# A change to a kernel

A Trainium2 kernel in raw Bass. Each change is traced through the code before it is run; then its result is given, and at the end why.

## The inputs

From the reference program:

~~~python
kernel_name = 'mk_hybrid_d1_jaxref_r8_3fbc50'
~~~

The reference program's inputs, by name, type and shape:

~~~text
L0_attn_a_x: float32 [1, 2048, 128]
L0_attn_a_Wq: float32 [128, 128]
L0_attn_a_bq: float32 [128]
L0_attn_a_Wk: float32 [128, 128]
L0_attn_a_bk: float32 [128]
L0_attn_a_Wv: float32 [128, 128]
L0_attn_a_bv: float32 [128]
L0_attn_a_Wo: float32 [128, 128]
L0_attn_a_bo: float32 [128]
L0_attn_b_g_ln: float32 [128]
L0_attn_b_Wq: float32 [128, 128]
L0_attn_b_Wkv: float32 [128, 256]
L0_attn_b_Wo: float32 [128, 128]
L0_ffn_q_w: float32 [1024, 128]
L0_ffn_k_w: float32 [1024, 128]
L0_ffn_v_w: float32 [64, 128, 128]
L0_ffn_o_w: float32 [64, 128, 128]
L0_ffn_sel_v_w: float32 [64, 128]
L0_ffn_sel_o_w: float32 [64, 128]
L0_ffn_route_scale: float32 [1]
~~~

## The kernel

This version passes the check below. Parts that the changes do not touch are left out, as marked.

~~~python
from contextlib import ExitStack
import math
import concourse.bass as bass
from concourse import mybir
F32 = mybir.dt.float32
F16 = mybir.dt.float16
BF16 = mybir.dt.bfloat16
ALU = mybir.AluOpType
ACT = mybir.ActivationFunctionType
AX = mybir.AxisListType
P = 128
T = 2048
NT = T // P
BLK = 512
NB = T // BLK
TPB = BLK // P
EPS = 1e-5
HA = 16
DA = P // HA
SCALE_A = DA ** -0.5
ROWS = 32
GROUPS = P // ROWS
HF = 8
EX = 8
SCALE_F = P ** -0.5
QUADS = HF * EX // 4
G_X = 64.0
G_W = 1024.0
G_Y = 128.0
G_C = 256.0
G_S = G_X * G_Y
ONE_K = 2048.0
G_M = G_S / ONE_K
SLOTS_C = 5
AHEAD_C = 4
LOG_P = 8 * math.log(2.0)
def hybrid_program(nc, x_in, Wq, bq, Wk, bk, Wv, bv, Wo, bo, g_ln, Wbq, Wbkv, Wbo,
                   q_w, k_w, v_w, o_w, sel_v_w, sel_o_w, route_scale, out):
    with ExitStack() as ctx:
        def sem(name):
            return ctx.enter_context(nc.semaphore(name))
        def sb(name, shape, dt=F32, stack=ctx):
            return stack.enter_context(nc.sbuf_tensor(name, shape, dt))
# ... lines 44 to 53 left out
        rs_col = sb("rs_col", [P, 1])
# ... lines 55 to 71 left out
            def sa(name, shape, dt=F32):
                return sb(name, shape, dt, a)
# ... lines 74 to 94 left out
        with ExitStack() as a:
            def sf(name, shape, dt=F32):
                return sb(name, shape, dt, a)
            x_hi = sf("x_hi", [P, T], F16)
            x_lo = sf("x_lo", [P, T], F16)
            xk_hi = sf("xk_hi", [P, T], F16)
            xk_lo = sf("xk_lo", [P, T], F16)
            gates = sf("gates", [P, NT, P])
            gp = xn
            gt = sf("gt", [P, 2, NT, P // 2])
            g1 = sf("g1", [P, 2, NT * HF])
            tie = sf("tie", [P, EX])
            y_hi = sf("y_hi", [P, NB, BLK], F16)
            y_lo = sf("y_lo", [P, NB, BLK], F16)
            mx = sf("mx", [P, TPB, NB])
            negm = sf("negm", [P, TPB])
            shift = sf("shift", [P, TPB], F16)
# ... lines 112 to 124 left out
            def sc(name, shape, dt=F32):
                return sb(name, shape, dt, a)
# ... lines 127 to 142 left out
        B = [ctx.enter_context(nc.psum_tensor(f"bank{i}", [P, BLK], F32)) for i in range(8)]
        ds = bass.ds
        def quarter(i):
            return i >> 2 if isinstance(i, int) else (i >> 2).with_bounds(min_val=i.min_val >> 2, max_val=i.max_val >> 2)
# ... lines 147 to 171 left out
        def top_half(x):
            return x.bitcast(BF16)[:, 1::2]
# ... lines 174 to 186 left out
            v.tensor_tensor(lnv[:, 3, :], lnv[:, 2, :], lnv[:, 2, :], ALU.mult).then_inc(s["chain"], 1)
            v.wait_ge(s["chain"], 5 * k + 2)
            v.tensor_tensor(lnv[:, 4, :], lnv[:, 3, :], lnv[:, 0, :], ALU.mult).then_inc(s["chain"], 1)
            v.wait_ge(s["chain"], 5 * k + 3)
            v.tensor_scalar(lnv[:, 3, :], lnv[:, 4, :], -0.5, 1.5, ALU.mult, ALU.add).then_inc(s["chain"], 1)
            v.wait_ge(s["chain"], 5 * k + 4)
            v.tensor_tensor(lnv[:, 5, :], lnv[:, 3, :], lnv[:, 2, :], ALU.mult).then_inc(s["chain"], 1)
# ... lines 194 to 197 left out
        def norm_scalar(a, k):
            a.wait_ge(ln_s["var"], k + 1)
            a.activation(lnv[:, 1, :], lnv[:, 0, :], ACT.Sqrt).then_inc(ln_s["root"], 1)
# ... lines 201 to 368 left out
        def expert_parts(n):
            h = n // 2
            return (x[:, h * EX:(h + 1) * EX, :].rearrange("p a b -> p (a b)")
                    for x in ((vw_hi, vw_lo), (ow_hi, ow_lo))[n % 2])
        def experts_scalar(a, n0, n1):
            for n in range(n0, n1):
                hi, _ = expert_parts(n)
                a.wait_ge(ld_e[n % 4], 16 * (n // 4 + 1))
                a.activation(stage[:, n % 4, :], stage[:, n % 4, :], ACT.Copy, scale=G_W).then_inc(e_up, 1)
                a.wait_ge(e_up, n + 1)
                a.activation(hi, stage[:, n % 4, :], ACT.Copy).then_inc(e_hi, 1)
        def experts_pool(g):
            for n in range(2 * HF):
                hi, lo = expert_parts(n)
                g.wait_ge(e_hi, n + 1)
                g.tensor_tensor(lo, stage[:, n % 4, :], hi, ALU.subtract).then_inc(e_lo, 1)
# ... lines 385 to 442 left out
        NI = HF * NB
        EXTRA_MX = (5, 7, 11)
        MX_AT = [[] for _ in range(NT)]
        for u in range(NT):
            MX_AT[[k for k in range(13) for _ in range(1 + (k in EXTRA_MX))][u]].append(u)
        MX_BANK = [7 if u in [x[1] for x in MX_AT if len(x) > 1] else 4 for u in range(NT)]
        MX_LAST = [max([w for w in range(u) if MX_BANK[w] == MX_BANK[u]], default=None) for u in range(NT)]
        def first_units():
            steps = []
            for kt in range(NT):
                steps.append([(0, kt + 2, q) for q in range(2) if kt + 2 < NT])
                if kt >= 8:
                    steps[-1].append((1, (kt - 8) // 2, kt % 2))
            return steps
        HEAD_START = [(0, t, q) for t in range(2) for q in range(2)]
        FIRST = first_units()
        FIRST_DONE = [(h, t) for h, t, q in HEAD_START + [u for st in FIRST for u in st] if q == 1]
        def parts(i):
            lo, hi = (i, i) if isinstance(i, int) else (i.min_val, i.max_val)
            return dict(att=hi < NI, mx=hi + 1 < NI, y=hi + 2 < NI, v=hi < NI - NB, o=lo >= 1)
        def f_mx(i):
            return parts(i)["mx"]
        def unit_base(i):
            if isinstance(i, int) and i == 0:
                return 2 * NT
            lo = i if isinstance(i, int) else i.min_val
            if lo < NI - NB:
                return i * 16 + (2 * NT + 8 - 16)
            return i * 8 + (2 * NT + 8 - 16 + 8 * (NI - NB))
        def over_iterations(eng, body):
            body(0)
            body(1)
            with eng.Fori(2, NI - NB) as i:
                body(i)
            with eng.Fori(NI - NB, NI - 2) as i:
                body(i)
            body(NI - 2)
            body(NI - 1)
            body(NI)
        def switch_tensor(pe, k):
            s = f_s[k]
            def queries(j):
                h, b = quarter(j), j & 3
                xs = [x[:, ds(b * BLK, BLK)] for x in (x_hi, x_lo)]
                pe.matmul(B[7][:, :], m_hi[:, h, :], xs[0], start=True, stop=False)
                pe.matmul(B[7][:, :], m_hi[:, h, :], xs[1], start=False, stop=False)
                pe.matmul(B[7][:, :], m_lo[:, h, :], xs[0], start=False, stop=True).then_inc(s["y_ps"], 1)
            def max_unit(j, u, bank, ready=None):
                t, kb = u // NB, u % NB
                if u == 0:
                    pe.wait_ge(s["y_hi"], j + 1)
                if ready is not None:
                    pe.wait_ge(s["mx"], ready)
                pe.matmul(B[bank][:, :], y_hi[:, j & 3, t * P:(t + 1) * P], xk_hi[:, kb * BLK:(kb + 1) * BLK],
                          start=True, stop=True).then_inc(s["mx_ps"], 1)
            def shift_rows(j):
                pe.wait_ge(s["shift"], j + 1)
                for t in range(TPB):
                    mm = pe.matmul(B[7][0:1, t * P:(t + 1) * P], shift[:, t:t + 1], ident16[:, :],
                                   start=True, stop=True)
                mm.then_inc(s["sh_ps"], 1)
            def scores(j, kt):
                if kt == 0:
                    pe.wait_ge(s["row"], j + 1)
                    pe.wait_ge(s["y_lo"], j + 1)
                if not (isinstance(j, int) and 16 * j + kt < 2):
                    pe.wait_ge(s["p"], j * 16 + (kt - 1))
                o, ks, b = B[kt % 2][:, :], slice(kt * P, (kt + 1) * P), j & 3
                pe.matmul(o, xk_hi[:, ks], y_hi[:, b, :], start=True, stop=False)
                pe.matmul(o, xk_hi[:, ks], y_lo[:, b, :], start=False, stop=False)
                pe.matmul(o, xk_lo[:, ks], y_hi[:, b, :], start=False, stop=True).then_inc(s["st_ps"], 1)
# ... lines 514 to 534 left out
            def unit(n, par, parts3, w_hi, w_lo, first):
                if not first:
                    pe.wait_ge(s["gated"], n * 4 - 4)
                hi, lo = parts3
                o = B[5 + par][:, :]
                wh, wl = (w.rearrange("p a b -> p (a b)") for w in (w_hi, w_lo))
                pe.matmul(o, hi, wh, start=True, stop=False)
                pe.matmul(o, hi, wl, start=False, stop=False)
                pe.matmul(o, lo, wh, start=False, stop=True).then_inc(s["vo_ps"], 1)
            def v_unit(n, par, h, t, q, first=False):
                ts = ds(t * P, P)
                ws = ds(h * EX + 4 * q, 4)
                unit(n, par, (x_hi[:, ts], x_lo[:, ts]), vw_hi[:, ws, :], vw_lo[:, ws, :], first)
            def o_unit(n, par, h, t, q):
                ts = slice(t * P, (t + 1) * P)
                ws = ds(h * EX + 4 * q, 4)
                unit(n, par, (cT[:, 0, ts], cT[:, 1, ts]), ow_hi[:, ws, :], ow_lo[:, ws, :], False)
            def turn_context(i):
                if parts(i)["att"]:
                    pe.wait_ge(s["row"], i + 1)
                pe.wait_ge(s["c_hi"], i)
                pe.wait_ge(s["c_lo"], i)
                turned = B[7][:, :].bitcast(F16)
                for w in range(2):
                    for t in range(TPB):
                        mm = pe.transpose(turned[:, w * BLK + t * P:w * BLK + (t + 1) * P],
                                          c16[:, w, t, :], ident16[:, :])
                mm.then_inc(s["ct_ps"], 1)
            def max_at(i, kt, second):
                if not f_mx(i) or len(MX_AT[kt]) <= second:
                    return
                u = MX_AT[kt][second]
                if u == 0 or MX_BANK[u] == 4:
                    ready = i * 16 + (17 + MX_LAST[u]) if u else i * 16 + 16
                else:
                    f = parts(i)
                    if kt < 8 and f["o"]:
                        pe.wait_ge(s["ct"], i)
                    elif kt > 8 and f["y"]:
                        pe.wait_ge(s["y_lo"], i + 3)
                    ready = None if MX_LAST[u] is None else i * 16 + (17 + MX_LAST[u])
                max_unit(i + 1, u, MX_BANK[u], ready)
            def body(i):
                f = parts(i)
                first = isinstance(i, int) and i == 0
                ub = unit_base(i)
                n0 = len(HEAD_START)
                for kt in range(NT):
                    if first:
                        if kt == 8 and k == 0:
                            pe.wait_ge(e_lo, 2 * HF)
                        for h, t, q in FIRST[kt]:
                            v_unit(n0, n0 % 2, h, t, q)
                            n0 += 1
                    elif f["v"] and kt < 8:
                        v_unit(ub + kt, kt % 2, quarter(i) + 1, (i & 3) * TPB + kt // 2, kt % 2)
                    max_at(i, kt, 0)
                    if f["o"] and kt == 3:
                        turn_context(i)
                    if f["o"] and kt >= 8:
                        if kt == 8:
                            pe.wait_ge(s["ct"], i)
                        j = i - 1
                        m = kt - 8
                        o_unit(ub + (8 if f["v"] else 0) + m, m % 2, quarter(j), m // 2, m % 2)
                    if f["y"] and kt == 8:
                        pe.wait_ge(s["mx"], i * 16 + (17 + MX_AT[7][1]))
                        queries(i + 2)
                    if f["mx"] and kt == 13:
                        pe.wait_ge(s["mx"], i * 16 + 32)
                        shift_rows(i + 1)
                    if f["att"]:
                        context(i, kt)
                        max_at(i, kt, 1)
                        if kt < NT - 2:
                            scores(i, kt + 2)
                        elif f["mx"]:
                            scores(i + 1, kt + 2 - NT)
# ... lines 613 to 642 left out
        def first_parts(kt, v_part):
            done = 2 + sum(q == 1 for st in FIRST[:kt] for _, _, q in st)
            for h, t, q in FIRST[kt]:
                if q == 1:
                    v_part(h, t, done % TPB, done)
                    done += 1
# ... lines 649 to 660 left out
            def queries(j):
                a.wait_ge(s["y_ps"], j + 1)
                a.activation(y_hi[:, j & 3, :], B[7][:, :], ACT.Copy,
                             scale=G_Y / (G_X * G_W)).then_inc(s["y_hi"], 1)
            def row(j):
                a.wait_ge(s["sh_ps"], j + 1)
                a.activation(y_hi[0:1, j & 3, :], B[7][0:1, :], ACT.Copy).then_inc(s["row"], 1)
            def exps(j, kt):
                n = j * 16 + kt
                a.wait_ge(s["st_ps"], n + 1)
                early = isinstance(j, int) and j == 0
                if not (early and kt < 4):
                    a.wait_ge(s["pv_ps"], n - 3)
                a.activation(p32[:, kt % 4, :], B[kt % 2][:, :], ACT.Exp,
                             scale=1.0 / G_S).then_inc(s["p"], 1)
            def v_part(h, t, tt, n):
                a.wait_ge(s["vsum"], n + 1)
                a.activation(v_hi[:, h & 1, t, 0:P], v32[:, tt, :], ACT.Copy).then_inc(s["v_hi"], 1)
            def body(i):
                f = parts(i)
                for kt in range(NT):
                    if f["att"] and kt == NT - 1:
                        a.wait_ge(s["pv_ps"], i * 16 + 16)
                        if f["o"]:
                            a.wait_ge(s["c32"], i)
                        for t in range(2):
                            a.activation(c_raw[:, 2 * t:2 * t + 2, :].rearrange("p a b -> p (a b)"),
                                         B[2 + t][:, 0:2 * (P + 1)], ACT.Copy).then_inc(s["c_raw"], 1)
                    if f["mx"] and kt == 13:
                        row(i + 1)
                    if f["att"]:
                        if kt < NT - 2:
                            exps(i, kt + 2)
                        elif f["mx"]:
                            exps(i + 1, kt + 2 - NT)
                    if f["o"] and kt == 1:
                        a.wait_ge(s["c32"], i)
                        a.activation(c16[:, 0, :, :].rearrange("p a b -> p (a b)"),
                                     c32[:, :, :].rearrange("p a b -> p (a b)"), ACT.Copy).then_inc(s["c_hi"], 1)
                    if f["o"] and kt == 4:
                        a.wait_ge(s["ct_ps"], i)
                        a.activation(cT[:, :, :].rearrange("p a b -> p (a b)"),
                                     B[7][:, :].bitcast(F16), ACT.Copy).then_inc(s["ct"], 1)
                    if isinstance(i, int) and i == 0:
                        first_parts(kt, v_part)
                    elif f["v"] and kt in (2, 4, 6, 8):
                        tt = kt // 2 - 1
                        v_part(quarter(i) + 1, (i & 3) * TPB + tt, tt, i * TPB + (NT + tt))
                    if f["y"] and kt == 8:
                        queries(i + 2)
# ... lines 711 to 723 left out
            def p_part(j, kt):
                g.wait_ge(s["p"], j * 16 + (kt + 1))
                if not (isinstance(j, int) and j == 0 and kt < 4):
                    g.wait_ge(s["pv_ps"], j * 16 + (kt - 3))
                g.tensor_tensor(p_lo[:, kt % 4, :], p32[:, kt % 4, :], top_half(p32[:, kt % 4, :]),
                                ALU.subtract).then_inc(s["p_lo"], 1)
            def v_part(h, t, tt, n):
                g.wait_ge(s["v_hi"], n + 1)
                g.tensor_tensor(v_lo[:, h & 1, t, :], v32[:, tt, :], v_hi[:, h & 1, t, 0:P],
                                ALU.subtract).then_inc(s["v_lo"], 1)
            def body(i):
                f = parts(i)
                for kt in range(NT):
                    if f["att"]:
                        if kt < NT - 2:
                            p_part(i, kt + 2)
                        elif f["mx"]:
                            p_part(i + 1, kt + 2 - NT)
                    if isinstance(i, int) and i == 0:
                        first_parts(kt, v_part)
                    elif f["v"] and kt in (3, 5, 7, 9):
                        tt = kt // 2 - 1
                        v_part(quarter(i) + 1, (i & 3) * TPB + tt, tt, i * TPB + (NT + tt))
# ... lines 747 to 754 left out
        def switch_vector(v, k):
# ... lines 756 to 759 left out
            for b in range(NB):
                bs = slice(b * BLK, (b + 1) * BLK)
                v.wait_ge(s["x_hi"], b + 1)
                v.scalar_tensor_tensor(x_lo[:, bs], B[b][:, :], G_X, x_hi[:, bs],
                                       ALU.mult, ALU.subtract).then_inc(s["x_lo"], 1)
            v.wait_ge(s["x_lo"], NB)
            v.tensor_copy(xk_hi[:, :], x_hi[:, :]).then_inc(s["xk"], 1)
            v.tensor_copy(xk_lo[:, :], x_lo[:, :]).then_inc(s["xk"], 1)
            v.memset(v_hi[:, :, :, P:P + 1], G_X / G_C).then_inc(s["ones"], 1)
            for e in range(EX):
                v.memset(tie[:, e:e + 1], float(EX - e)).then_inc(s["choice"], 1)
            chain = [EX]
            def link(ins):
                ins.then_inc(s["choice"], 1)
                chain[0] += 1
                v.wait_ge(s["choice"], chain[0])
            def queries(j):
                v.wait_ge(s["y_hi"], j + 1)
                v.scalar_tensor_tensor(y_lo[:, j & 3, :], B[7][:, :], G_Y / (G_X * G_W), y_hi[:, j & 3, :],
                                       ALU.mult, ALU.subtract).then_inc(s["y_lo"], 1)
            def max_unit(j, u, bank):
                v.wait_ge(s["mx_ps"], j * 16 + (u + 1))
                v.tensor_reduce(mx[:, u // NB, u % NB:u % NB + 1], B[bank][:, :], AX.X,
                                ALU.max).then_inc(s["mx"], 1)
            def shift_of(j):
                v.wait_ge(s["mx"], j * 16 + 16)
                v.tensor_reduce(negm[:, :], mx[:, :, :], AX.X, ALU.max, negate=True).then_inc(s["negm"], 1)
                v.wait_ge(s["negm"], j + 1)
                v.tensor_scalar(shift[:, :], negm[:, :], G_M / G_S, G_M * LOG_P,
                                ALU.mult, ALU.add).then_inc(s["shift"], 1)
            def choose(half, h0, h1, gain):
                nh = h1 - h0
                cs = slice(half * 64 + h0 * EX, half * 64 + h1 * EX)
                prob = gp[:, :, cs]
                g_out = gates[:, :, cs]
                four = lambda x: x.rearrange("p t (h e) -> p t h e", e=EX)
                one = lambda n: g1[:, n, 0:NT * nh]
                over = lambda n: one(n).rearrange("p (t h a) -> p t h a", h=nh, a=1).broadcast_to([P, NT, nh, EX])
                ties = tie[:, :].rearrange("p (a b e) -> p a b e", a=1, b=1).broadcast_to([P, NT, nh, EX])
                A, C = gt[:, 0, :, 0:nh * EX], gt[:, 1, :, 0:nh * EX]
                link(v.tensor_reduce(one(0), four(prob), AX.X, ALU.max))
                link(v.tensor_tensor(four(A), four(prob), over(0), ALU.is_equal))
                link(v.tensor_tensor(four(C), four(A), ties, ALU.mult))
                link(v.tensor_reduce(one(1), four(C), AX.X, ALU.max))
                link(v.tensor_tensor(four(A), four(C), over(1), ALU.is_equal))
                link(v.scalar_tensor_tensor(C, A, -4.0, prob, ALU.mult, ALU.add))
                link(v.tensor_reduce(one(0), four(C), AX.X, ALU.max))
                link(v.tensor_tensor(four(g_out), four(C), over(0), ALU.is_equal))
                link(v.tensor_tensor(four(C), four(g_out), ties, ALU.mult))
                link(v.tensor_reduce(one(1), four(C), AX.X, ALU.max))
                link(v.tensor_tensor(four(g_out), four(C), over(1), ALU.is_equal))
                link(v.tensor_tensor(C, A, g_out, ALU.add))
                link(v.tensor_tensor(A, C, prob, ALU.mult))
                link(v.tensor_reduce(one(0), four(A), AX.X, ALU.add))
                link(v.tensor_scalar(one(1), one(0), 1e-9, None, ALU.max))
                link(v.reciprocal(one(0), one(1)))
                link(v.tensor_scalar(one(1), one(0), rs_col[:, 0:1], gain, ALU.mult, ALU.mult))
                link(v.tensor_tensor(four(g_out), four(A), over(1), ALU.mult))
            def gate_unit(n, par, tile, col, q, even, odd):
                v.wait_ge(s["vo_ps"], n + 1)
                for r in range(4):
                    acc = (even, odd)[r % 2]
                    ps = B[5 + par][:, r * P:(r + 1) * P]
                    gate = gates[:, tile, ds(col + r, 1)]
                    fresh = q == 0 and r < 2 and (acc is odd or even is not odd and fresh_even[0])
                    if fresh:
                        v.tensor_scalar(acc, ps, gate, None, ALU.mult).then_inc(s["gated"], 1)
                    else:
                        if not (q == 0 and r < 2):
                            v.wait_ge(s["gated"], n * 4 + (r - 1))
                        v.scalar_tensor_tensor(acc, ps, gate, acc, ALU.mult, ALU.add).then_inc(s["gated"], 1)
                if q == 1:
                    v.wait_ge(s["gated"], n * 4 + 4)
            fresh_even = [True]
            def v_gates(n, par, h, t, tt, q, first):
                fresh_even[0] = True
                gate_unit(n, par, t, h * EX + 4 * q, q, va[:, tt, 0, :], va[:, tt, 1, :])
                if q == 1:
                    if first is not None:
                        v.wait_ge(s["v_lo"], first)
                    v.tensor_tensor(v32[:, tt, :], va[:, tt, 0, :], va[:, tt, 1, :], ALU.add).then_inc(s["vsum"], 1)
            def o_gates(n, par, h, t, tt, q):
                fresh_even[0] = False
                xr = x_res[:, t, :]
                gate_unit(n, par, t, P // 2 + h * EX + 4 * q, q, xr, o_b[:, tt % 2, :])
                if q == 1:
                    v.tensor_tensor(xr, xr, o_b[:, tt % 2, :], ALU.add).then_inc(s["res"], 1)
            def max_at(i, kt, second):
                if f_mx(i) and len(MX_AT[kt]) > second:
                    u = MX_AT[kt][second]
                    max_unit(i + 1, u, MX_BANK[u])
            v_gain, o_gain = G_X / (G_X * G_W), 1.0 / (G_C * G_W)
            def body(i):
                f = parts(i)
                first = isinstance(i, int) and i == 0
                ub = unit_base(i)
                n0 = len(HEAD_START)
                done = n0 // 2
                j = i - 1
                if isinstance(i, int) and i == 1:
                    choose(0, 2, HF, v_gain)
                for kt in range(NT):
                    if first:
                        for h, t, q in FIRST[kt]:
                            slot = FIRST_DONE.index((h, t))
                            v_gates(n0, n0 % 2, h, t, slot % TPB, q, slot - TPB + 1 if slot >= TPB else None)
                            n0 += 1
                    elif f["v"] and kt < 8:
                        tt = kt // 2
                        v_gates(ub + kt, kt % 2, quarter(i) + 1, (i & 3) * TPB + tt, tt, kt % 2,
                                i * TPB + (NT + tt - TPB + 1))
                    max_at(i, kt, 0)
                    if f["mx"] and kt == 12:
                        shift_of(i + 1)
                    if f["o"] and kt == 1:
                        v.wait_ge(s["c_raw"], i * 2)
                        v.reciprocal(c_rec[:, :], c_raw[:, :, P]).then_inc(s["c_rec"], 1)
                        v.wait_ge(s["c_rec"], i)
                        v.tensor_tensor(c32[:, :, :], c_raw[:, :, 0:P],
                                        c_rec[:, :].rearrange("p (t a) -> p t a", a=1).broadcast_to([P, TPB, P]),
                                        ALU.mult).then_inc(s["c32"], 1)
                    if f["o"] and kt == 2:
                        v.wait_ge(s["c_hi"], i)
                        v.tensor_tensor(c16[:, 1], c32[:, :, :], c16[:, 0], ALU.subtract).then_inc(s["c_lo"], 1)
                    if f["o"] and kt >= 8:
                        m = kt - 8
                        if m == 0 and not (isinstance(i, int) and i == 1):
                            v.wait_ge(s["res"], j * TPB)
                        o_gates(ub + (8 if f["v"] else 0) + m, m % 2, quarter(j), (j & 3) * TPB + m // 2,
                                m // 2, m % 2)
                    max_at(i, kt, 1)
                    if f["y"] and kt == 8:
                        queries(i + 2)
                if first:
                    choose(1, 0, HF, o_gain)
            v.wait_ge(s["lg"], NB)
            queries(0)
            queries(1)
            for u in range(NT):
                max_unit(0, u, 4 + u % 3)
            shift_of(0)
            choose(0, 0, 2, v_gain)
            for n, (h, t, q) in enumerate(HEAD_START):
                v_gates(n, n % 2, h, t, t, q, None)
            over_iterations(v, body)
        UNITS = [(t, kb) for t in range(NT) for kb in range(t // TPB + 1)]
        STEPS = [(b, kt) for b in range(NB) for kt in range(TPB * (b + 1))]
        NS = len(STEPS)
        EXTRA_C = 6
        UNIT_AT = [[] for _ in range(NS)]
        for u in range(NS):
            UNIT_AT[[k for k in range(NS - EXTRA_C) for _ in range(1 + (k % 5 == 4))][u]].append(u)
        SHIFT_AT = [next(k for k in range(NS) if 2 * (b + 1) * (b + 2) - 1 in UNIT_AT[k]) for b in range(NB)]
        ROW_AT = [k + 2 for k in SHIFT_AT]
        SCORE_BANK = (0, 1, 3, 6)
        LO_AHEAD = 3
        ON_VECTOR = [n % 3 == 2 for n in range(NS)]
        LO_RANK = [sum(x == ON_VECTOR[n] for x in ON_VECTOR[:n + 1]) for n in range(NS)]
        def lo_part(eng, s, h, n):
            _, q0, q1, _ = step_span(n)
            slot = n % SLOTS_C
            eng.wait_ge(s["p"], h * NS + (n + 1))
            eng.tensor_tensor(pl_c[:, slot, 0:q1 - q0], p_c[:, slot, 0:q1 - q0],
                              top_half(p_c[:, slot, 0:q1 - q0]),
                              ALU.subtract).then_inc(s["lo_v" if ON_VECTOR[n] else "lo_g"], 1)
        def lo_parts(eng, s, h, n, nxt, vector):
            m = (n + LO_AHEAD) % NS
            if ON_VECTOR[m] == vector and (n + LO_AHEAD < NS or nxt):
                lo_part(eng, s, h if n + LO_AHEAD < NS else h + 1, m)
        def unit_span(u):
            t, kb = UNITS[u]
            return t, kb, min(BLK, (t + 1) * P - kb * BLK)
        def step_span(n):
            b, kt = STEPS[n]
            return kt, max(b * BLK, kt * P), (b + 1) * BLK, kt * P >= b * BLK
        def over_heads(eng, body):
            body(0, True, True)
            with eng.Fori(1, HA - 2) as h:
                body(h, True, True)
            body(HA - 2, True, False)
            body(HA - 1, False, False)
        def causal_tensor(pe):
# ... lines 942 to 948 left out
            def keys_queries(n):
                b = n % NB
                pe.wait_ge(s["xt"], b + 1)
                if n >= 2:
                    pe.wait_ge(s["kq_lo"], n - 1)
                pe.matmul(B[4 + n % 2][:, :], wbkv[:, 0:P] if n < NB else wbq[:, :],
                          xT[:, b * BLK:(b + 1) * BLK], start=True, stop=True).then_inc(s["kq_ps"], 1)
            def stack(n):
                kind = n // NB
                pe.wait_ge(s["kq_lo"], n + 1)
                for g in range(GROUPS):
                    m = GROUPS * n + g
                    if m >= 4:
                        pe.wait_ge(s["st_v" if m % 2 else "st_a"], (m - 4) // 2 + 1)
                    for part, kq in ((0, kq_hi), (1, kq_lo)):
                        mm = pe.matmul(B[m % 4][:, :], place[:, kind, part, g * P:(g + 1) * P],
                                       kq[:, n % 2, :], start=part == 0, stop=part == 1)
                    mm.then_inc(s["st_ps"], 1)
# ... lines 967 to 970 left out
            for n in range(2 * NB):
# ... lines 972 to 975 left out
                if 0 <= b < NB:
                    if b >= 2:
                        pe.wait_ge(s["v_lo"], b - 1)
                    for t in range(TPB):
                        tt = b * TPB + t
                        mm = pe.matmul(B[6 + b % 2][:, t * P:(t + 1) * P], xT[:, tt * P:(tt + 1) * P],
                                       wbkv[:, P:2 * P], start=True, stop=True)
                    mm.then_inc(s["v_ps"], 1)
            def max_unit(h, u):
                t, kb, w = unit_span(u)
                if u == 0:
                    pe.wait_ge(s["qh"], h + 1)
                if not (isinstance(h, int) and h == 0 and u < 2):
                    pe.wait_ge(s["mx"], h * NS + (u - 1))
                o = B[4 + u % 2]
                last = kb == t // TPB
                mm = pe.matmul(o[:, 0:w], q_hd[:, h & 1, t * P:(t + 1) * P],
                               k_st[:, quarter(h), kb * BLK:kb * BLK + w], start=True, stop=not last)
                if last:
                    mm = pe.matmul(o[:, w - P:w], big_id[:, :], dg[:, 0, :], start=False, stop=True)
                mm.then_inc(s["mx_ps"], 1)
            def shift_rows(h, b):
                pe.wait_ge(s["shift"], h * NB + (b + 1))
                if not (isinstance(h, int) and h == 0 and b == 0):
                    pe.wait_ge(s["row"], h * NB + b)
                for t in range(TPB):
                    mm = pe.matmul(B[7][0:1, t * P:(t + 1) * P], csh[:, b * TPB + t:b * TPB + t + 1],
                                   ident16[:, :], start=True, stop=True)
                mm.then_inc(s["sh_ps"], 1)
            def scores(h, n):
                kt, q0, q1, diag = step_span(n)
                if kt == 0:
                    pe.wait_ge(s["row"], h * NB + (STEPS[n][0] + 1))
                if not (isinstance(h, int) and h == 0 and n < 4):
                    pe.wait_ge(s["p"], h * NS + (n - 3))
                o = B[SCORE_BANK[n % 4]]
                mm = pe.matmul(o[:, 0:q1 - q0], k_st[:, quarter(h), kt * P:(kt + 1) * P],
                               q_hd[:, h & 1, q0:q1], start=True, stop=not diag)
                if diag:
                    mm = pe.matmul(o[:, 0:P], big_id[:, :], dg[:, 1, :], start=False, stop=True)
                mm.then_inc(s["s_ps"], 1)
            def context(h, n):
# ... lines 1018 to 1021 left out
                kind = ON_VECTOR[n]
                pe.wait_ge(s["lo_v" if kind else "lo_g"], h * ON_VECTOR.count(kind) + LO_RANK[n])
                for t in range(q0 // P, q1 // P):
                    c = t * P - q0
# ... lines 1026 to 1030 left out
                mm.then_inc(s["pv_ps"], 1)
            def body(h, nxt, _):
                for n in range(NS):
                    if nxt:
                        for u in UNIT_AT[n]:
                            max_unit(h + 1, u)
                        if n in ROW_AT:
                            shift_rows(h + 1, ROW_AT.index(n))
                    context(h, n)
                    if n + AHEAD_C < NS:
                        scores(h, n + AHEAD_C)
                    elif nxt:
                        scores(h + 1, n + AHEAD_C - NS)
            for u in range(NS):
                max_unit(0, u)
            pe.wait_ge(s["v_lo"], NB)
            pe.wait_ge(s["st_a"], GROUPS * NB)
            pe.wait_ge(s["st_v"], GROUPS * NB)
            for b in range(NB):
                shift_rows(0, b)
            for n in range(AHEAD_C):
                scores(0, n)
# ... lines 1053 to 1066 left out
        def causal_scalar(a):
# ... lines 1068 to 1074 left out
            def hi(n):
                a.wait_ge(s["kq_ps"], n + 1)
                if n >= 2:
                    a.wait_ge(s["st_ps"], GROUPS * (n - 1))
                a.activation(kq_hi[:, n % 2, :], B[4 + n % 2][:, :], ACT.Copy,
                             scale=G_X if n < NB else G_Y * SCALE_A).then_inc(s["kq_hi"], 1)
            hi(0)
            hi(1)
            for n in range(2 * NB):
# ... lines 1084 to 1095 left out
                if 0 <= b < NB:
# ... lines 1097 to 1099 left out
                    a.activation(v17[:, b * TPB:(b + 1) * TPB, :, 0:DA],
                                 B[6 + b % 2][:, :].rearrange("p (t h c) -> p t h c", t=TPB, h=HA), ACT.Copy,
                                 scale=G_X).then_inc(s["v_hi"], 1)
            def row(h, b):
                a.wait_ge(s["sh_ps"], h * NB + (b + 1))
                a.activation(q_hd[0:1, h & 1, b * BLK:(b + 1) * BLK], B[7][0:1, :],
                             ACT.Copy).then_inc(s["row"], 1)
            def exps(h, n):
                _, q0, q1, _ = step_span(n)
                a.wait_ge(s["s_ps"], h * NS + (n + 1))
                if not (isinstance(h, int) and h == 0 and n < SLOTS_C):
                    a.wait_ge(s["pv_ps"], h * NS + (n - (SLOTS_C - 1)))
                a.activation(p_c[:, n % SLOTS_C, 0:q1 - q0], B[SCORE_BANK[n % 4]][:, 0:q1 - q0], ACT.Exp,
                             scale=1.0 / G_S).then_inc(s["p"], 1)
            def body(h, nxt, _):
                for n in range(NS):
                    if nxt and n in ROW_AT:
                        row(h + 1, ROW_AT.index(n))
                    if n == NS - 1:
                        a.wait_ge(s["pv_ps"], h * NS + NS)
                        if not (isinstance(h, int) and h == 0):
                            a.wait_ge(s["o"], h)
                        a.activation(o_raw[:, :, :].rearrange("p a b -> p (a b)"),
                                     B[2][:, 0:NT * (2 * DA + 1)], ACT.Copy).then_inc(s["raw"], 1)
                    if n + AHEAD_C < NS:
                        exps(h, n + AHEAD_C)
                    elif nxt:
                        exps(h + 1, n + AHEAD_C - NS)
# ... lines 1128 to 1135 left out
        def causal_pool(g):
            s = c_s
            def body(h, nxt, _):
                for n in range(NS):
                    lo_parts(g, s, h, n, nxt, False)
            for n in range(LO_AHEAD):
                if not ON_VECTOR[n]:
                    lo_part(g, s, 0, n)
            over_heads(g, body)
        def causal_vector(v):
# ... lines 1146 to 1154 left out
            def lo(n):
                v.wait_ge(s["kq_hi"], n + 1)
                v.scalar_tensor_tensor(kq_lo[:, n % 2, :], B[4 + n % 2][:, :], G_X if n < NB else G_Y * SCALE_A,
                                       kq_hi[:, n % 2, :], ALU.mult, ALU.subtract).then_inc(s["kq_lo"], 1)
            lo(0)
            lo(1)
            for n in range(2 * NB):
                bs = slice(n % NB * BLK, (n % NB + 1) * BLK)
                for g in range(1, GROUPS, 2):
                    m = GROUPS * n + g
                    v.wait_ge(s["st_ps"], m + 1)
                    if n < NB:
                        v.tensor_scalar(k_st[:, g, bs], B[m % 4][:, :], row_one[:, 0:1], None,
                                        ALU.add).then_inc(s["st_v"], 1)
                    else:
                        v.tensor_copy(q_st[:, g, bs], B[m % 4][:, :]).then_inc(s["st_v"], 1)
# ... lines 1171 to 1173 left out
                if 0 <= b < NB:
                    v.wait_ge(s["v_hi"], b + 1)
                    v.scalar_tensor_tensor(
                        v17[:, b * TPB:(b + 1) * TPB, :, DA + 1:2 * DA + 1].rearrange("p t h c -> p (t h) c"),
                        B[6 + b % 2][:, :].rearrange("p (t c) -> p t c", c=DA), G_X,
                        v17[:, b * TPB:(b + 1) * TPB, :, 0:DA].rearrange("p t h c -> p (t h) c"),
                        ALU.mult, ALU.subtract).then_inc(s["v_lo"], 1)
            def head_queries(h):
                v.tensor_scalar(q_hd[:, h & 1, :], q_st[:, quarter(h), :], hd_mask[:, ds(h & 3, 1)], None,
                                ALU.mult).then_inc(s["qh"], 1)
            def max_unit(h, u):
                t, kb, w = unit_span(u)
                v.wait_ge(s["mx_ps"], h * NS + (u + 1))
                v.tensor_reduce(cmx[:, t, kb:kb + 1], B[4 + u % 2][:, 0:w], AX.X, ALU.max).then_inc(s["mx"], 1)
            def shift_of(h, b):
                bs = slice(b * TPB, (b + 1) * TPB)
                v.wait_ge(s["mx"], h * NS + 2 * (b + 1) * (b + 2))
                v.tensor_reduce(cneg[:, bs], cmx[:, bs, :], AX.X, ALU.max, negate=True).then_inc(s["neg"], 1)
                v.wait_ge(s["neg"], h * NB + (b + 1))
                v.tensor_scalar(csh[:, bs], cneg[:, bs], G_M / G_S, G_M * LOG_P,
                                ALU.mult, ALU.add).then_inc(s["shift"], 1)
            def outputs(h):
                v.wait_ge(s["raw"], h + 1)
                v.reciprocal(c_rec2[:, :], o_raw[:, :, DA]).then_inc(s["rec"], 1)
                v.tensor_tensor(o_sum[:, :, :], o_raw[:, :, 0:DA], o_raw[:, :, DA + 1:2 * DA + 1],
                                ALU.add).then_inc(s["rec"], 1)
                v.wait_ge(s["rec"], h * 2 + 2)
                v.tensor_tensor(o_nat[:, :, ds(h * DA, DA)], o_sum[:, :, :],
                                c_rec2[:, :].rearrange("p (t a) -> p t a", a=1).broadcast_to([P, NT, DA]),
                                ALU.mult).then_inc(s["o"], 1)
            def body(h, nxt, nxt2):
                for n in range(NS):
                    if nxt:
                        for u in UNIT_AT[n]:
                            max_unit(h + 1, u)
                        if n in SHIFT_AT:
                            shift_of(h + 1, SHIFT_AT.index(n))
                    lo_parts(v, s, h, n, nxt, True)
                    if n == 2 and not (isinstance(h, int) and h == 0):
                        outputs(h - 1)
                    if n == NS - AHEAD_C and nxt2:
                        v.wait_ge(s["s_ps"], h * NS + NS)
                        head_queries(h + 2)
# ... lines 1217 to 1235 left out
        def _(sp):
            loads(sp)
            sp.wait_ge(f_s[1]["res"], NT * HF)
            sp.dma_start(out.rearrange("b (t p) c -> p (b t) c", p=P), x_res[:, :, :]).then_inc(out_done, 16)
            sp.wait_ge(out_done, 16)
        @block.tensor
        def _(pe):
            linear_tensor(pe)
            switch_tensor(pe, 0)
            causal_tensor(pe)
            switch_tensor(pe, 1)
        @block.scalar
        def _(a):
            linear_scalar(a)
            switch_scalar(a, 0)
            causal_scalar(a)
            switch_scalar(a, 1)
        @block.vector
        def _(v):
            linear_vector(v)
            switch_vector(v, 0)
            causal_vector(v)
            switch_vector(v, 1)
        @block.gpsimd
        def _(g):
            constants_pool(g)
            experts_pool(g)
            causal_constants_pool(g)
            switch_pool(g, 0)
            causal_pool(g)
            switch_pool(g, 1)
_INS = ['L0_attn_a_x', 'L0_attn_a_Wq', 'L0_attn_a_bq', 'L0_attn_a_Wk', 'L0_attn_a_bk', 'L0_attn_a_Wv',
# ... lines 1268 to 1270 left out
def kernel(**inputs):
# ... lines 1272 to 1277 left out
    for name in _INS:
        a = _np.ascontiguousarray(inputs[name])
        arrays[f"in_{name}_dram"] = a
        args.append(nc.dram_tensor(f"in_{name}_dram", a.shape, _mybir.dt.from_np(a.dtype), kind="ExternalInput").ap())
    shape = inputs['L0_attn_a_x'].shape
    args.append(nc.dram_tensor("out_0_dram", shape, F32, kind="ExternalOutput").ap())
# ... lines 1284 to 1287 left out
~~~

## The check

Each version is built for the chip and then run in the instruction-level simulator with its race detector on. The run must end, and the outputs must be finite and agree with the reference within bounds. A version can fail by a data race, a semaphore race, a deadlock, NaN or inf, wrong values, a read of memory that it has not written, or a refusal by the build. The simulator fills memory that was never written with NaN and refuses most reads of bytes that still belong to an earlier tile. The race detector takes semaphore waits and drains, with what follows from them, as order. Queue order serves between TensorE's matmuls and transposes, except in the row-tile case below; on another engine it does not order a compute instruction's write after an earlier compute instruction's read, whatever the distance. It also counts as data races, when nothing orders them, two engines on one PSUM bank and 32-partition quadrant, reads included; two matmuls from different row tiles of one tiling mode into one bank and quadrant; and two Pool instructions in which different Q7 cores both read or both write the same 16 partitions, the cores being counted from each operand's start partition. A wait on an engine's compute instruction covers its earlier compute instructions. Most reads of SBUF or PSUM bytes last written under another tensor's name are refused, padding included.

## Change 1, to the kernel above

~~~diff
--- before.py
+++ after.py
@@ -102,7 +102,7 @@
             gates = sf("gates", [P, NT, P])
             gp = xn
             gt = sf("gt", [P, 2, NT, P // 2])
-            g1 = sf("g1", [P, 2, NT * HF])
+            g1 = sf("g1", [P, 3, NT * HF])
             tie = sf("tie", [P, EX])
             y_hi = sf("y_hi", [P, NB, BLK], F16)
             y_lo = sf("y_lo", [P, NB, BLK], F16)
@@ -471,8 +471,9 @@
             return i * 8 + (2 * NT + 8 - 16 + 8 * (NI - NB))
         def over_iterations(eng, body):
             body(0)
-            body(1)
-            with eng.Fori(2, NI - NB) as i:
+            for i in range(1, NB):
+                body(i)
+            with eng.Fori(NB, NI - NB) as i:
                 body(i)
             with eng.Fori(NI - NB, NI - 2) as i:
                 body(i)
@@ -580,6 +581,7 @@
                 ub = unit_base(i)
                 n0 = len(HEAD_START)
                 for kt in range(NT):
+                    max_at(i, kt, 0)
                     if first:
                         if kt == 8 and k == 0:
                             pe.wait_ge(e_lo, 2 * HF)
@@ -588,7 +590,6 @@
                             n0 += 1
                     elif f["v"] and kt < 8:
                         v_unit(ub + kt, kt % 2, quarter(i) + 1, (i & 3) * TPB + kt // 2, kt % 2)
-                    max_at(i, kt, 0)
                     if f["o"] and kt == 3:
                         turn_context(i)
                     if f["o"] and kt >= 8:
@@ -769,10 +770,7 @@
             for e in range(EX):
                 v.memset(tie[:, e:e + 1], float(EX - e)).then_inc(s["choice"], 1)
             chain = [EX]
-            def link(ins):
-                ins.then_inc(s["choice"], 1)
-                chain[0] += 1
-                v.wait_ge(s["choice"], chain[0])
+            v_gain, o_gain = G_X / (G_X * G_W), 1.0 / (G_C * G_W)
             def queries(j):
                 v.wait_ge(s["y_hi"], j + 1)
                 v.scalar_tensor_tensor(y_lo[:, j & 3, :], B[7][:, :], G_Y / (G_X * G_W), y_hi[:, j & 3, :],
@@ -787,34 +785,63 @@
                 v.wait_ge(s["negm"], j + 1)
                 v.tensor_scalar(shift[:, :], negm[:, :], G_M / G_S, G_M * LOG_P,
                                 ALU.mult, ALU.add).then_inc(s["shift"], 1)
-            def choose(half, h0, h1, gain):
+            def choice_step(n, half, h0, h1):
                 nh = h1 - h0
                 cs = slice(half * 64 + h0 * EX, half * 64 + h1 * EX)
-                prob = gp[:, :, cs]
-                g_out = gates[:, :, cs]
+                prob, gate = gp[:, :, cs], gates[:, :, cs]
                 four = lambda x: x.rearrange("p t (h e) -> p t h e", e=EX)
                 one = lambda n: g1[:, n, 0:NT * nh]
                 over = lambda n: one(n).rearrange("p (t h a) -> p t h a", h=nh, a=1).broadcast_to([P, NT, nh, EX])
                 ties = tie[:, :].rearrange("p (a b e) -> p a b e", a=1, b=1).broadcast_to([P, NT, nh, EX])
                 A, C = gt[:, 0, :, 0:nh * EX], gt[:, 1, :, 0:nh * EX]
-                link(v.tensor_reduce(one(0), four(prob), AX.X, ALU.max))
-                link(v.tensor_tensor(four(A), four(prob), over(0), ALU.is_equal))
-                link(v.tensor_tensor(four(C), four(A), ties, ALU.mult))
-                link(v.tensor_reduce(one(1), four(C), AX.X, ALU.max))
-                link(v.tensor_tensor(four(A), four(C), over(1), ALU.is_equal))
-                link(v.scalar_tensor_tensor(C, A, -4.0, prob, ALU.mult, ALU.add))
-                link(v.tensor_reduce(one(0), four(C), AX.X, ALU.max))
-                link(v.tensor_tensor(four(g_out), four(C), over(0), ALU.is_equal))
-                link(v.tensor_tensor(four(C), four(g_out), ties, ALU.mult))
-                link(v.tensor_reduce(one(1), four(C), AX.X, ALU.max))
-                link(v.tensor_tensor(four(g_out), four(C), over(1), ALU.is_equal))
-                link(v.tensor_tensor(C, A, g_out, ALU.add))
-                link(v.tensor_tensor(A, C, prob, ALU.mult))
-                link(v.tensor_reduce(one(0), four(A), AX.X, ALU.add))
-                link(v.tensor_scalar(one(1), one(0), 1e-9, None, ALU.max))
-                link(v.reciprocal(one(0), one(1)))
-                link(v.tensor_scalar(one(1), one(0), rs_col[:, 0:1], gain, ALU.mult, ALU.mult))
-                link(v.tensor_tensor(four(g_out), four(A), over(1), ALU.mult))
+                v.wait_ge(s["choice"], chain[0])
+                chain[0] += 1
+                if n == 0:
+                    ins = v.tensor_reduce(one(0), four(prob), AX.X, ALU.max)
+                elif n == 1:
+                    ins = v.tensor_tensor(four(A), four(prob), over(0), ALU.is_equal)
+                elif n == 2:
+                    ins = v.tensor_tensor(four(C), four(A), ties, ALU.mult)
+                elif n == 3:
+                    ins = v.tensor_reduce(one(2), four(C), AX.X, ALU.max)
+                elif n == 4:
+                    ins = v.tensor_tensor(four(A), four(C), over(2), ALU.is_equal)
+                elif n == 5:
+                    ins = v.scalar_tensor_tensor(C, A, -4.0, prob, ALU.mult, ALU.add)
+                elif n == 6:
+                    ins = v.tensor_reduce(one(1), four(C), AX.X, ALU.max)
+                elif n == 7:
+                    ins = v.tensor_tensor(four(gate), four(C), over(1), ALU.is_equal)
+                elif n == 8:
+                    ins = v.tensor_tensor(four(C), four(gate), ties, ALU.mult)
+                elif n == 9:
+                    ins = v.tensor_reduce(one(2), four(C), AX.X, ALU.max)
+                elif n == 10:
+                    ins = v.tensor_tensor(four(gate), four(C), over(2), ALU.is_equal)
+                elif n == 11:
+                    ins = v.tensor_tensor(C, A, gate, ALU.add)
+                elif n == 12:
+                    ins = v.tensor_tensor(A, C, prob, ALU.mult)
+                elif n == 13:
+                    ins = v.tensor_tensor(one(2), one(0), one(1), ALU.add)
+                elif n == 14:
+                    ins = v.tensor_scalar(one(0), one(2), 1e-9, None, ALU.max)
+                elif n == 15:
+                    ins = v.reciprocal(one(1), one(0))
+                elif n == 16:
+                    ins = v.tensor_scalar(one(2), one(1), rs_col[:, 0:1], (v_gain, o_gain)[half],
+                                          ALU.mult, ALU.mult)
+                else:
+                    ins = v.tensor_tensor(four(gate), four(A), over(2), ALU.mult)
+                ins.then_inc(s["choice"], 1)
+            CHOICE_STEPS = 18
+            CHOICES = {1: (1, 0, 2), 2: (0, 2, HF), 3: (1, 2, HF)}
+            def choice_at(i, kt):
+                if i > 1 and kt == 0 or i == 1 and kt == 8:
+                    v.wait_ge(s["choice"], chain[0])
+                for n in range(CHOICE_STEPS):
+                    if n * (7 if i == 1 else NT) // CHOICE_STEPS == kt:
+                        choice_step(n, *CHOICES[i])
             def gate_unit(n, par, tile, col, q, even, odd):
                 v.wait_ge(s["vo_ps"], n + 1)
                 for r in range(4):
@@ -848,17 +875,21 @@
                 if f_mx(i) and len(MX_AT[kt]) > second:
                     u = MX_AT[kt][second]
                     max_unit(i + 1, u, MX_BANK[u])
-            v_gain, o_gain = G_X / (G_X * G_W), 1.0 / (G_C * G_W)
             def body(i):
                 f = parts(i)
                 first = isinstance(i, int) and i == 0
                 ub = unit_base(i)
                 n0 = len(HEAD_START)
-                done = n0 // 2
+                i_choice = isinstance(i, int) and i in CHOICES
+                if not isinstance(i, int) and i.min_val == NB:
+                    v.wait_ge(s["choice"], chain[0])
                 j = i - 1
-                if isinstance(i, int) and i == 1:
-                    choose(0, 2, HF, v_gain)
                 for kt in range(NT):
+                    max_at(i, kt, 0)
+                    if f["mx"] and kt == 12:
+                        shift_of(i + 1)
+                    if i_choice:
+                        choice_at(i, kt)
                     if first:
                         for h, t, q in FIRST[kt]:
                             slot = FIRST_DONE.index((h, t))
@@ -868,9 +899,6 @@
                         tt = kt // 2
                         v_gates(ub + kt, kt % 2, quarter(i) + 1, (i & 3) * TPB + tt, tt, kt % 2,
                                 i * TPB + (NT + tt - TPB + 1))
-                    max_at(i, kt, 0)
-                    if f["mx"] and kt == 12:
-                        shift_of(i + 1)
                     if f["o"] and kt == 1:
                         v.wait_ge(s["c_raw"], i * 2)
                         v.reciprocal(c_rec[:, :], c_raw[:, :, P]).then_inc(s["c_rec"], 1)
@@ -890,15 +918,15 @@
                     max_at(i, kt, 1)
                     if f["y"] and kt == 8:
                         queries(i + 2)
-                if first:
-                    choose(1, 0, HF, o_gain)
             v.wait_ge(s["lg"], NB)
             queries(0)
             queries(1)
             for u in range(NT):
                 max_unit(0, u, 4 + u % 3)
             shift_of(0)
-            choose(0, 0, 2, v_gain)
+            for n in range(CHOICE_STEPS):
+                choice_step(n, 0, 0, 2)
+            v.wait_ge(s["choice"], chain[0])
             for n, (h, t, q) in enumerate(HEAD_START):
                 v_gates(n, n % 2, h, t, t, q, None)
             over_iterations(v, body)
@@ -911,7 +939,7 @@
             UNIT_AT[[k for k in range(NS - EXTRA_C) for _ in range(1 + (k % 5 == 4))][u]].append(u)
         SHIFT_AT = [next(k for k in range(NS) if 2 * (b + 1) * (b + 2) - 1 in UNIT_AT[k]) for b in range(NB)]
         ROW_AT = [k + 2 for k in SHIFT_AT]
-        SCORE_BANK = (0, 1, 3, 6)
+        SCORE_BANK, UNIT_BANK = (0, 1, 3), (4, 5, 6)
         LO_AHEAD = 3
         ON_VECTOR = [n % 3 == 2 for n in range(NS)]
         LO_RANK = [sum(x == ON_VECTOR[n] for x in ON_VECTOR[:n + 1]) for n in range(NS)]
@@ -985,9 +1013,11 @@
                 t, kb, w = unit_span(u)
                 if u == 0:
                     pe.wait_ge(s["qh"], h + 1)
-                if not (isinstance(h, int) and h == 0 and u < 2):
-                    pe.wait_ge(s["mx"], h * NS + (u - 1))
-                o = B[4 + u % 2]
+                if u >= 3:
+                    pe.wait_ge(s["mx"], h * NS + (u - 2))
+                elif not (isinstance(h, int) and h == 0):
+                    pe.wait_ge(s["mx"], h * NS)
+                o = B[UNIT_BANK[u % 3]]
                 last = kb == t // TPB
                 mm = pe.matmul(o[:, 0:w], q_hd[:, h & 1, t * P:(t + 1) * P],
                                k_st[:, quarter(h), kb * BLK:kb * BLK + w], start=True, stop=not last)
@@ -1006,9 +1036,11 @@
                 kt, q0, q1, diag = step_span(n)
                 if kt == 0:
                     pe.wait_ge(s["row"], h * NB + (STEPS[n][0] + 1))
-                if not (isinstance(h, int) and h == 0 and n < 4):
-                    pe.wait_ge(s["p"], h * NS + (n - 3))
-                o = B[SCORE_BANK[n % 4]]
+                if n >= 3:
+                    pe.wait_ge(s["p"], h * NS + (n - 2))
+                elif not (isinstance(h, int) and h == 0):
+                    pe.wait_ge(s["p"], h * NS + max(m + 1 - NS for m in range(NS) if m % 3 == n))
+                o = B[SCORE_BANK[n % 3]]
                 mm = pe.matmul(o[:, 0:q1 - q0], k_st[:, quarter(h), kt * P:(kt + 1) * P],
                                q_hd[:, h & 1, q0:q1], start=True, stop=not diag)
                 if diag:
@@ -1041,9 +1073,9 @@
                         scores(h, n + AHEAD_C)
                     elif nxt:
                         scores(h + 1, n + AHEAD_C - NS)
+            pe.wait_ge(s["v_lo"], NB)
             for u in range(NS):
                 max_unit(0, u)
-            pe.wait_ge(s["v_lo"], NB)
             pe.wait_ge(s["st_a"], GROUPS * NB)
             pe.wait_ge(s["st_v"], GROUPS * NB)
             for b in range(NB):
@@ -1109,7 +1141,7 @@
                 a.wait_ge(s["s_ps"], h * NS + (n + 1))
                 if not (isinstance(h, int) and h == 0 and n < SLOTS_C):
                     a.wait_ge(s["pv_ps"], h * NS + (n - (SLOTS_C - 1)))
-                a.activation(p_c[:, n % SLOTS_C, 0:q1 - q0], B[SCORE_BANK[n % 4]][:, 0:q1 - q0], ACT.Exp,
+                a.activation(p_c[:, n % SLOTS_C, 0:q1 - q0], B[SCORE_BANK[n % 3]][:, 0:q1 - q0], ACT.Exp,
                              scale=1.0 / G_S).then_inc(s["p"], 1)
             def body(h, nxt, _):
                 for n in range(NS):
@@ -1184,7 +1216,7 @@
             def max_unit(h, u):
                 t, kb, w = unit_span(u)
                 v.wait_ge(s["mx_ps"], h * NS + (u + 1))
-                v.tensor_reduce(cmx[:, t, kb:kb + 1], B[4 + u % 2][:, 0:w], AX.X, ALU.max).then_inc(s["mx"], 1)
+                v.tensor_reduce(cmx[:, t, kb:kb + 1], B[UNIT_BANK[u % 3]][:, 0:w], AX.X, ALU.max).then_inc(s["mx"], 1)
             def shift_of(h, b):
                 bs = slice(b * TPB, (b + 1) * TPB)
                 v.wait_ge(s["mx"], h * NS + 2 * (b + 1) * (b + 2))
~~~

### Trace

1. The hunks, in order.
- `g1` goes from two planes to three: 512 more bytes per partition.
- `over_iterations`: trips 2 and 3 become Python trips and the first loop starts at 4, for every engine using it.
- `switch_tensor` body: `max_at(i, kt, 0)` moves ahead of the V units (banks 5, 6).
- `link` goes; `v_gain, o_gain` move up.
- `choose` becomes `choice_step`, 18 steps on `choice`, `g1`, `gt` and `gates`, with a new denominator.
- `CHOICES`/`choice_at` spread the steps over trips 1, 2 and 3.
- Vector body: `max_at` and `shift_of` move ahead of the gates; a `choice` wait enters the loop from 4.
- `choose(1, 0, HF)` at the end of trip 0 goes; the preamble runs 18 steps and one wait.
- Causal: score banks become (0, 1, 3) and unit banks (4, 5, 6), with new `mx` and `p` waits; the `v_lo` wait moves up; Scalar and Vector reads follow.

2. Space. Other allocations are left out and the growth is 512 bytes, so no sum is formed. Gain names: all uses shown lie after the new definition. `link` and `done` have no remaining user in the Vector lines printed.

3. Trips 1 to 3 as ints. NI = 8·4 = 32, NB = 4. `parts(3)` gives att, mx, y, v and o true, as the loop gave. `unit_base(1)` = 16 + 24 = 40; trip 0 uses 4 + 28 + 8 = 40 units, so it agrees. `unit_base(4)` = 88 continues from `unit_base(3)` = 72 plus 16. In `exps` and `p_part` the int exceptions need `j == 0`; in `scores` the exception needs 16j + kt < 2. None is taken wrongly at j = 1 to 4. `context` is partly left out, but already took int 1.

4. Is the order of the choice steps kept? Each step begins with `v.wait_ge(s["choice"], chain[0])`, then raises the chain by one. The first waits for 8, the `tie` memsets. The preamble ends at 26, trip 1 at 44, trip 2 at 62 and trip 3 at 80. Every step waits for the one before it, so reads after writes and writes after reads on `g1`, `gt` and `gates` are ordered. Vector alone increments and waits on it, and no wait has two possible sets of increments.

5. Is the new denominator equal? Step 0 leaves the largest probability in `one(0)`. Steps 3, 4, 9 and 10 use `one(2)`, so `one(0)` survives. Step 5 gives `prob` where A is 0 and prob − 4 where A is 1; step 6 puts the second largest in `one(1)`. Step 13 adds the two. The old code summed A after A = C·prob, with C one on exactly those two experts and zero elsewhere; the sum is the same as long as the second largest exceeds the largest minus 4, which the old selection needed too. Step 14 writes `one(0)`, 15 `one(1)`, 16 `one(2)`, and 17 multiplies A by `one(2)`. Each source is still live. Step 13 takes two SBUF inputs from partition 0, so both start in one quadrant.

6. Are gates written before they are read? V gates use head `quarter(i) + 1`: trip 0 uses heads 0 and 1, covered by the preamble and its wait for 26. Trips 1 to 3 use head 1. Trip 4 is the first with head 2. `CHOICES[2]` = (0, 2, 8) finishes in trip 2, waited at trip 3, kt 0. Output gates start at trip 1, kt 8, with head 0 of half 1. In trip 1, n·7//18 runs from 0 to 6, so all 18 steps are issued by kt 6, and kt 8 waits for 44 before `o_gates`. Head 2 of half 1 is first needed at trip 9; those steps end at 17·16//18 = 15 in trip 3, and the loop's `i.min_val == NB` branch waits for 80. Columns written in trip 1 (64 to 79) are not those read then by V gates (8 to 15), and the half-0 writes of trip 2 start at column 16 while it reads 8 to 15 and 64 to 71.

7. `gp = xn` is now read until trip 3. The printed switch code shows no writer of `xn`, and later writers come after the wait for 80.

8. Does the reordered max unit deadlock the switch? At trip 0, kt 0, TensorE waits `y_hi` 2 and `mx` 16, both served by the preamble. Vector then goes through choice and the head start and takes max unit 0, already issued, then the V gates. At kt = 8, TensorE issues max unit 10 after `mx` for unit 8, which Vector took at kt 7, then three V units, each waiting `gated` up to two units back. Vector takes max first, then the V gates in the same order. At kt 12 unit 15 is reduced just before `shift_of`, whose 16 results are then all issued. Both queues keep one mutual order.

9. Bank 7 units are u = 6, 9 and 14. Their `ct` and `y_lo` waits are untouched; 6 and 14 are second units and did not move, and 9 is also second (kt 7). The moved units use bank 4, with `MX_LAST` closing the read before the overwrite. V units use 5 and 6. No conflict is added. The `negm` wait in `shift_of` still completes the read of `mx` before the next trip writes it.

10. Causal score banks. NS = 4 + 8 + 12 + 16 = 40. `scores(h, 3)` overwrites bank 0 after `p` ≥ 40h + 1, so exp 0 is done. For n = 39 the wait is 40h + 37, which covers exp 36. At a head boundary, n = 0 follows step 39 of the old head in bank 0 and waits for 40h; n = 1 follows 37 and waits 40h − 2; n = 2 follows 38 and waits 40h − 1. Each is exactly the last reader. Since 40 % 3 = 1, this boundary is the place a plain n − 3 would have failed; the `max(...)` expression handles it.

11. Four ahead with three banks: can it hang? After context n, TensorE issues scores n + 4 and waits for exp n + 1. That exp needs scores n + 1, issued earlier, and `pv_ps` for context n − 4. Both precede. At start, `scores(0, 3)` waits for exp 0, after the shift rows are out. The Scalar preamble is partly left out; exp 0 itself needs only `s_ps` 1. Vector's wait for `s_ps` 40h + 40 at n = 36 needs scores 39, issued at n = 35 after exp 36, so it resolves.

12. Unit banks. For u ≥ 3 the wait covers unit u − 3; for later heads, u < 3 waits for all 40h. Both sides use `UNIT_BANK[u % 3]`. On head 0, bank 6 last held V parts: `v_lo` ≥ 4 now comes before the first unit, and each `v_lo` itself waits `v_hi`, so Scalar's read is covered too. Banks 4 and 5 are closed by `kq_lo` in `stack`. Vector issues its V parts before its units, so the earlier wait is met. Scores no longer touch bank 6, so units there collide with nothing printed.

13. Weighing. No fault was found. The riskiest new access is the first score of a new head over bank 0, closed by `pe.wait_ge(s["p"], h * NS + max(m + 1 - NS ...))`; next is bank 6 for head 0, closed by the moved `v_lo` wait. What remains is the partly hidden causal tails and `context`. The forecast is that the version passes.

Verdict before the run: it passes the check (chance of passing: 89 in 100).

### Result

The version passed the check.

## Why change 1 passed

A near version failed with a data race:

~~~text
RaceCondition: Single-core race (core 0)
READ(gates) without proper synchronization with prior op WRITE(gates) which is DVE instruction #219, but this READ is only synchronized with DVE instructions through #218.
Prior Instruction I-14461 : DVE TensorTensor wait:S[f0_choice]>=25 out=[dt.float32@gates_set:[[2048, 128], [128, 16], [1, 16]]] in=[dt.float32@gt_set:[[2048, 128], [64, 16], [1, 16]], dt.float32@g1_set+256:[[384, 128], [1, 32], [0, 8]]] op=AluOpType.mult  update:S[f0_choice]++1
[cut]
~~~

From that version to this one:

~~~diff
--- before.py
+++ after.py
@@ -838,4 +838,6 @@
             CHOICES = {1: (1, 0, 2), 2: (0, 2, HF), 3: (1, 2, HF)}
             def choice_at(i, kt):
+                if i > 1 and kt == 0 or i == 1 and kt == 8:
+                    v.wait_ge(s["choice"], chain[0])
                 for n in range(CHOICE_STEPS):
                     if n * (7 if i == 1 else NT) // CHOICE_STEPS == kt:
@@ -880,4 +882,6 @@
                 n0 = len(HEAD_START)
                 i_choice = isinstance(i, int) and i in CHOICES
+                if not isinstance(i, int) and i.min_val == NB:
+                    v.wait_ge(s["choice"], chain[0])
                 j = i - 1
                 for kt in range(NT):
@@ -923,4 +927,5 @@
             for n in range(CHOICE_STEPS):
                 choice_step(n, 0, 0, 2)
+            v.wait_ge(s["choice"], chain[0])
             for n, (h, t, q) in enumerate(HEAD_START):
                 v_gates(n, n % 2, h, t, t, q, None)
~~~

The change removes `link`, which had put a wait on `choice` after every choice instruction, the last included. `choice_step` now waits before each instruction, so the final write of `gates`, the `else` branch's multiply, has no wait of its own behind it. In the preamble `chain` starts at 8, so that last step waits for 25 and raises `choice` to 26.

The added `v.wait_ge(s["choice"], chain[0])` before the `HEAD_START` loop waits for 26. Only then does `gate_unit` read `gates[:, tile, ds(col + r, 1)]`.

The near version lacks that line. Its message names the prior write: DVE #219, waiting for `f0_choice` 25, output 16 columns wide. That is this last step for heads 0 and 1, and the read was synchronized only through #218. The reader is not named; likely it is the first head-start gate, since its other wait, `vo_ps`, is TensorE's.

The deciding rule comes from the check and the message: outside TensorE's matmuls and transposes, same-engine order does not make a read follow a write. The Trainium skill's VectorE page agrees, measuring a per-partition scalar read stale from the preceding op without a semaphore.

The other restored waits look redundant in the printed code (not run): gate units wait on `gated` after the last choice step of each trip, a wait covers earlier instructions, and at kt 0 of trips 2 and 3 the first `choice_step` makes the same wait itself.

On a chip. No chip run of this version is shown, and a pass in the simulator leaves that open.

The trace in hindsight. The forecast was right. Step 6 decided it: it took the preamble "and its wait for 26" as what covers the first V gates, and 8 + 18 = 26 is exactly the count the near version failed to await. Step 4's chain values 26, 44, 62 and 80 recount correctly, as do the unit bases 40 and 88, the bank-7 units 6, 9 and 14, and the head-boundary waits 40h, 40h − 2 and 40h − 1. Step 7 rests on left-out lines for later writers of `xn`, and steps 11 and 12 partly on the hidden causal preambles and `context`; the pass settles those doubts for the simulator only.

To carry over. When a chain that waited after each instruction is changed to wait before each one, check that the last instruction's result still gets a wait before its first reader, even on the same Vector queue.
